# A change to a kernel

A Trainium2 kernel in raw Bass. Each change is traced through the code before it is run; then its result is given, and at the end why.

## The inputs

From the reference program:

~~~python
kernel_name = 'mk_gnn_resnorm_d2_gnn_r8_2baa54'
~~~

The reference program's inputs, by name, type and shape:

~~~text
x: float32 [12500, 128]
src: int32 [412500]
dst: int32 [412500]
edge_attr_4: float32 [412500, 4]
edge_attr_64: float32 [412500, 64]
node_vec1: float32 [12500, 1]
L0_gnn_W1: float32 [128, 128]
L0_gnn_b1: float32 [128]
L0_gnn_W2: float32 [128, 128]
L0_gnn_b2: float32 [128]
L1_gnn_W_sc0: float32 [32, 32]
L1_gnn_W_sc1: float32 [32, 32]
L1_gnn_W_l1_0: float32 [32, 32]
L1_gnn_W_l1_1: float32 [32, 32]
L1_gnn_W_fc1: float32 [64, 64]
L1_gnn_W_fc2: float32 [64, 128]
L1_gnn_W_l2_A0: float32 [32, 32]
L1_gnn_W_l2_B0: float32 [32, 32]
L1_gnn_W_l2_C1: float32 [32, 32]
L1_gnn_W_l2_D1: float32 [32, 32]
L1_gnn_W_l3_A: float32 [32, 1]
L1_gnn_W_l3_B: float32 [32, 1]
~~~

## The kernel

This version passes the check below. Parts that the changes do not touch are left out, as marked.

~~~python
from contextlib import ExitStack
import numpy as np
import concourse.bass as bass
from concourse import mybir
from concourse.alu_op_type import AluOpType as ALU
ACT = mybir.ActivationFunctionType
AX = mybir.AxisListType
F32 = mybir.dt.float32
BF16 = mybir.dt.bfloat16
I32 = mybir.dt.int32
P = 128
N = 12500
E = 412500
D = 128
MUL = 32
ES = 64
NB = -(-N // P)
TAIL = N - (NB - 1) * P
T = 8
GE = P * T
NG = -(-E // GE)
SLOTS = 4
FAR = 1 << 14
HP = 125
HC = E // HP
HT = 22
NCH = HC // HT
# ... lines 28 to 38 stand in the diff
TAU_C = float(np.float32(2 * np.pi - TAU_A - TAU_B))
def split_groups(engine, body):
    rounds = NG // SLOTS
    for g in range(SLOTS):
        body(g, g, 0)
    with engine.Fori(1, rounds) as r:
        for s in range(SLOTS):
            body(r * SLOTS + s, s, r)
    for g in range(rounds * SLOTS, NG):
        body(g, g % SLOTS, rounds)
def node_steps(engine, body):
    full = [P] * QB
    body(0, 0, full)
    body(1, 1, full)
    with engine.Fori(1, NQ // 2) as h:
# ... lines 54 to 59 stand in the diff
                 dram[bass.ds(step * (QB * P), QB * P), :].rearrange("(s p) d -> p s d", p=P))]
    out = []
    for j, n in enumerate(blocks):
        r0 = (step * QB + j) * P
        out.append((slice(0, n), slice(j, j + 1), dram[r0:r0 + n, :].rearrange("(s p) d -> p s d", s=1)))
    return out
def later(g, n):
    return not isinstance(g, int) or g >= n
def worked_out(engine, reg, value):
    if isinstance(value, int):
        return value
    engine.reg_mov(reg, value)
    return reg
class Bounds:
    def __init__(self, engine, name, c):
        self.engine, self.c = engine, c
        self.pairs = [[engine.alloc_register(f"{name}_{p}{i}") for i in range(4)] for p in "ab"]
    def load(self, g, pair):
        self.engine.load(self.pairs[pair], self.c.bounds[0:1, bass.ds(g * 2, 4)])
    def load_next(self, g, slot):
        if slot % 2 == 1 and (not isinstance(g, int) or g + 1 < NG):
            self.load(g + 1, (slot // 2 + 1) % 2)
    def of(self, slot):
        pair = self.pairs[slot // 2]
        return pair[slot % 2 * 2], pair[slot % 2 * 2 + 1]
def constants(nc, c, w):
    ctx = ExitStack()
    with ctx:
        def sb(name, shape, dt=F32):
            return ctx.enter_context(nc.sbuf_tensor(name, shape, dt))
        def sem(name):
            return ctx.enter_context(nc.semaphore(name))
# ... lines 92 to 102 left out
        w_ad = sb("w_ad", [P, MUL])
        w_bc = sb("w_bc", [P, MUL])
# ... lines 105 to 110 left out
        with nc.Block() as block:
            @block.gpsimd
            def _(pool):
                pool.iota(iota_i[:], [[1, P]], base=0, channel_multiplier=0).then_inc(iotas, 1)
                pool.iota(col_i[:], [[1, 1]], base=0, channel_multiplier=1).then_inc(iotas, 1)
                pool.iota(vec_i[:], [[1, 3], [3, MUL]], base=MUL, channel_multiplier=-1).then_inc(iotas, 1)
                pool.iota(quad_i[:], [[-MUL, 4]], base=0, channel_multiplier=1).then_inc(iotas, 1)
            @block.sync
            def _(sp):
                def load(dst, src):
                    n_loads[0] += 1
                    sp.dma_start(dst, src).then_inc(loaded, 16)
# ... lines 123 to 134 left out
                for k in range(3):
                    rows = slice(MUL * (k + 1), MUL * (k + 2))
# ... lines 137 to 148 left out
            def _(dve):
# ... lines 150 to 167 left out
                for k in range(3):
                    at = MUL * (k + 1)
# ... lines 170 to 183 left out
    ctx = ExitStack()
    with ctx:
        def sb(name, shape, dt=F32):
            return ctx.enter_context(nc.sbuf_tensor(name, shape, dt))
        def sem(name):
            return ctx.enter_context(nc.semaphore(name))
# ... lines 190 to 195 left out
        base = sb("bt_base", [P, TC])
        landed = sem("bt_landed")
        step = sem("bt_step")
        stored = sem("bt_stored")
# ... lines 200 to 233 left out
    ctx = ExitStack()
    with ctx:
        def sb(name, shape, dt=F32):
            return ctx.enter_context(nc.sbuf_tensor(name, shape, dt))
        def sem(name):
            return ctx.enter_context(nc.semaphore(name))
# ... lines 240 to 249 left out
        root = sb("h_root", [P, NB])
        counts = ctx.enter_context(nc.psum_tensor("h_counts", [NB, 512], F32))
        turned = ctx.enter_context(nc.psum_tensor("h_turned", [P, 512], F32))
# ... lines 253 to 257 left out
        turned_ready = sem("h_turned_ready")
        degree_ready = sem("h_degree_ready")
        root_ready = sem("h_root_ready")
        with nc.Block() as block:
            @block.sync
            def _(sp):
                sp.dma_start(src_i[:], src.rearrange("(p c) -> p c", p=HP)).then_inc(landed, 16)
                sp.wait_ge(split, 1)
                sp.dma_start(vec_rows[0:NB - 1, :],
                             node_vec[0:(NB - 1) * P, :].rearrange("(b p) e -> b (p e)", p=P)).then_inc(landed, 16)
                sp.dma_start(vec_rows[NB - 1:NB, 0:TAIL],
                             node_vec[(NB - 1) * P:N, :].rearrange("(b p) e -> b (p e)", b=1)).then_inc(landed, 16)
            @block.gpsimd
            def _(pool):
                pool.memset(vec_rows[96:NB, :], 0.0).then_inc(split, 1)
# ... lines 273 to 303 left out
            def _(act):
                act.wait_ge(degree_ready, 1)
                act.activation(root[:], degree[:], ACT.Sqrt).then_inc(root_ready, 1)
# ... lines 307 to 326 left out
    ctx = ExitStack()
    with ctx:
        xin = ctx.enter_context(nc.sbuf_tensor("s_in", [P, 2, QB, D], F32))
        out = ctx.enter_context(nc.sbuf_tensor("s_out", [P, 2, QB, D], F32))
        landed = [ctx.enter_context(nc.semaphore(f"s_landed{i}")) for i in range(2)]
        stored = [ctx.enter_context(nc.semaphore(f"s_stored{i}")) for i in range(2)]
        tail = ctx.enter_context(nc.semaphore("s_tail"))
# ... lines 334 to 336 left out
            def _(sp):
                def body(i, b, blocks):
                    if later(i, 2):
                        sp.wait_ge(scaled, i - 1)
                    for p, s, rows in rows_of(x, i, blocks):
                        sp.dma_start(xin[p, b, s], rows).then_inc(tail if blocks[-1] < P else landed[b], 16)
                node_steps(sp, body)
# ... lines 344 to 359 left out
                def body(i, b, blocks):
                    act.wait_ge(scaled, i + 1)
                    for p, s, rows in rows_of(table, i, blocks):
                        act.dma_start(rows, out[p, b, s]).then_inc(stored[b], 16)
# ... lines 364 to 367 left out
def convolve_edges(nc, c, name, table, edges, acc, degree_row):
    ctx = ExitStack()
    with ctx:
        def sb(n, shape, dt=F32):
            return ctx.enter_context(nc.sbuf_tensor(f"{name}_{n}", shape, dt))
        def ps(n):
            return ctx.enter_context(nc.psum_tensor(f"{name}_{n}", [P, 512], F32))
        def sem(n):
            return ctx.enter_context(nc.semaphore(f"{name}_{n}"))
        ends = sb("ends", [P, SLOTS, 2 * T], I32)
        rows = sb("rows", [P, SLOTS, T, D])
# ... lines 379 to 391 left out
        with nc.Block() as block:
# ... lines 393 to 468 left out
            def _(pe):
# ... lines 470 to 473 left out
                def body(g, slot, r):
# ... lines 475 to 477 left out
                    with pe.Fori(first, past):
                        pe.wait_ge(rows_landed[slot], rows_due)
                        pe.wait_ge(hot_ready, visits)
                        for t in range(T):
                            mm = pe.matmul(sums[:, 0:P], rows[:, slot, t, :], hot[:, t, :],
                                           start=t == 0, stop=t == T - 1)
                            if degree_row is not None:
                                mm = pe.matmul(counts[0:1, 0:P], c.one_row[:], hot[:, t, :],
# ... lines 486 to 489 left out
def inward_degrees(nc, c, degree_row, degree_dram):
    ctx = ExitStack()
    with ctx:
        rows = ctx.enter_context(nc.sbuf_tensor("i_rows", [NB, P], F32))
        degree = ctx.enter_context(nc.sbuf_tensor("i_degree", [P, NB], F32))
        root = ctx.enter_context(nc.sbuf_tensor("i_root", [P, NB], F32))
        turned = ctx.enter_context(nc.psum_tensor("i_turned", [P, 512], F32))
        stored, landed, turned_ready, degree_ready, root_ready, din_ready = [
            ctx.enter_context(nc.semaphore("i_" + n))
            for n in ("stored", "landed", "turned_ready", "degree_ready", "root_ready", "din_ready")]
        with nc.Block() as block:
            @block.sync
            def _(sp):
                sp.dma_start(degree_dram.rearrange("(a b) p -> a (b p)", a=1),
                             degree_row[0:1, 0:NB, :].rearrange("a b p -> a (b p)")).then_inc(stored, 16)
                sp.wait_ge(stored, 16)
                sp.dma_start(rows[:], degree_dram).then_inc(landed, 16)
            @block.tensor
            def _(pe):
                pe.wait_ge(landed, 16)
                pe.transpose(turned[:, 0:NB], rows[:], c.ident[0:NB, 0:NB]).then_inc(turned_ready, 1)
            @block.scalar
            def _(act):
                act.wait_ge(degree_ready, 1)
                act.activation(root[:], degree[:], ACT.Sqrt).then_inc(root_ready, 1)
            @block.vector
            def _(dve):
                dve.wait_ge(turned_ready, 1)
                dve.tensor_scalar(degree[:], turned[:, 0:NB], 1.0, None, ALU.max).then_inc(degree_ready, 1)
                dve.wait_ge(root_ready, 1)
                dve.reciprocal(c.din[:], root[:]).then_inc(din_ready, 1)
                dve.wait_ge(din_ready, 1)
                dve.tensor_tensor(c.dinout[:], c.din[:], c.dout[:], ALU.mult)
def first_nodes(nc, c, acc, table):
    ctx = ExitStack()
    with ctx:
        agg = ctx.enter_context(nc.sbuf_tensor("n1_agg", [P, 2, QB, P], F32))
        bias = ctx.enter_context(nc.sbuf_tensor("n1_bias", [P, 2, QB, D], F32))
        out = ctx.enter_context(nc.sbuf_tensor("n1_out", [P, 2, QB, D], F32))
        prod = [ctx.enter_context(nc.psum_tensor(f"n1_prod{b}", [P, QB, D], F32)) for b in range(2)]
        agg_ready, prod_ready, bias_ready, made = [
            ctx.enter_context(nc.semaphore("n1_" + n)) for n in ("agg_ready", "prod_ready", "bias_ready", "made")]
        stored = [ctx.enter_context(nc.semaphore(f"n1_stored{i}")) for i in range(2)]
        with nc.Block() as block:
            @block.scalar
            def _(act):
                def body(i, b, blocks):
                    if later(i, 2):
                        act.wait_ge(prod_ready, i - 1)
                    act.activation(agg[:, b, 0:len(blocks)], acc[:, bass.ds(i * QB, len(blocks)), :],
                                   ACT.Copy).then_inc(agg_ready, 1)
                node_steps(act, body)
            @block.tensor
            def _(pe):
                def body(i, b, blocks):
                    pe.wait_ge(agg_ready, i + 1)
                    if later(i, 2):
                        pe.wait_ge(made, i - 1)
                    for j, n in enumerate(blocks):
                        mm = pe.matmul(prod[b][0:n, j, :], agg[:, b, j, 0:n], c.w1[:], start=True, stop=True)
                    mm.then_inc(prod_ready, 1)
                node_steps(pe, body)
            @block.vector
            def _(dve):
                def body(i, b, blocks):
                    if later(i, 2):
                        dve.wait_ge(stored[b], (i - b) * 8)
                        dve.wait_ge(made, i - 1)
                    for j, n in enumerate(blocks):
                        last = dve.tensor_scalar(bias[0:n, b, j], c.b1[0:n], c.dout[0:n, bass.ds(i * QB + j, 1)],
                                                 None, ALU.mult)
                    last.then_inc(bias_ready, 1)
                    dve.wait_ge(bias_ready, i + 1)
                    dve.wait_ge(prod_ready, i + 1)
                    for j, n in enumerate(blocks):
                        last = dve.scalar_tensor_tensor(out[0:n, b, j], prod[b][0:n, j, :],
                                                        c.dinout[0:n, bass.ds(i * QB + j, 1)], bias[0:n, b, j],
                                                        ALU.mult, ALU.add)
                    last.then_inc(made, 1)
                node_steps(dve, body)
            @block.sync
            def _(sp):
                def body(i, b, blocks):
                    sp.wait_ge(made, i + 1)
                    for p, s, rows in rows_of(table, i, blocks):
                        sp.dma_start(rows, out[p, b, s]).then_inc(stored[b], 16)
                node_steps(sp, body)
                for b in range(2):
                    sp.wait_ge(stored[b], 16 * stores_of(b))
# ... lines 579 to 617 stand in the diff
        def sb(n, shape):
            return ctx.enter_context(nc.sbuf_tensor("n2_" + n, shape, F32))
        def sem(n):
# ... lines 621 to 738 stand in the diff
        def sb(n, shape, dt=F32):
            return ctx.enter_context(nc.sbuf_tensor("t_" + n, shape, dt))
        def ps(n, shape=(P, 512)):
            return ctx.enter_context(nc.psum_tensor("t_" + n, list(shape), F32))
        def sem(n):
            return ctx.enter_context(nc.semaphore("t_" + n))
        ends = sb("ends", [P, SLOTS, 2 * T], I32)
        attrs = sb("attrs", [P, SLOTS, T, 4])
        scal = sb("scal", [P, SLOTS, T * ES])
        rows = sb("rows", [P, SLOTS, T, D])
        scal_t = sb("scal_t", [P, T // 2 * P])
        hidden = sb("hidden", [P, T // 2 * P])
        ad = sb("ad", [P, 2, T, 2 * MUL])
        cg = sb("cg", [P, T, MUL])
        ge = sb("ge", [P, T, 3, MUL])
# ... lines 754 to 761 left out
        turned = ps("turned")
# ... lines 763 to 770 left out
        turned_ready, scal_t_ready, layer1_ready, hidden_ready, weight_ready, msg_ready, chain_sem = [
            sem(n) for n in ("turned_ready", "scal_t_ready", "layer1_ready", "hidden_ready", "weight_ready",
                             "msg_ready", "chain")]
        ad_ready = sem("ad_ready")
        with nc.Block() as block:
            @block.sync
            def _(sp):
                past_reg, landed_reg = sp.alloc_register("t_sp_past"), sp.alloc_register("t_sp_landed")
                def body(g, slot, r):
                    at = g * GE if not isinstance(g, int) else min(g * GE, E - GE)
                    if later(g, SLOTS):
                        past = worked_out(sp, past_reg, g - (SLOTS - 1))
                        landed = worked_out(sp, landed_reg, r * (16 * T))
                        sp.wait_ge(turned_ready, past)
# ... lines 785 to 814 left out
            def _(act):
                def turn(g):
                    act.wait_ge(turned_ready, g + 1)
                    if later(g, 1):
                        act.wait_ge(layer1_ready, g)
                    act.activation(scal_t[:], turned[:], ACT.Copy).then_inc(scal_t_ready, 1)
# ... lines 821 to 825 left out
                def scale_ad(g, slot, r):
# ... lines 827 to 830 left out
                    for t in range(T):
                        mul = act.activation(ad[:, slot % 2, t], weight[slot % 2][:, t, 0:2 * MUL], ACT.Copy,
                                             scale=attrs[:, slot, t, 0:1])
# ... lines 834 to 839 left out
                def body(g, slot, r):
                    if not isinstance(g, int) or g + 2 < NG:
                        turn(g + 2)
                    if not isinstance(g, int) or g + 1 < NG:
                        scale_ad(g + 1, (slot + 1) % SLOTS, r + (slot + 1) // SLOTS)
                    if not isinstance(g, int) or g + 2 < NG:
                        hide(g + 2)
                split_groups(act, body)
            @block.tensor
            def _(pe):
# ... lines 850 to 866 left out
                def layer_2(g, b):
# ... lines 868 to 870 left out
                    for j in range(T // 2):
                        mm = pe.matmul(weight[b][:, 2 * j:2 * j + 2, :], hidden[:, j * P:(j + 1) * P],
# ... lines 873 to 879 left out
                def body(g, slot, r):
# ... lines 881 to 889 left out
                    with pe.Fori(first, past):
# ... lines 891 to 895 left out
                        for t in range(T):
                            mm = pe.matmul(sums[:, P:2 * P], msg_bc[:, slot % 2, t, :], hot[:, t, :],
# ... lines 898 to 902 left out
            def _(dve):
# ... lines 904 to 916 left out
                LINKS = 5
                def add_sums():
                    at = dve.snap(before, min_val=0, max_val=NB)
# ... lines 920 to 924 left out
                def messages(g, slot, r):
# ... lines 926 to 931 left out
                    base = g * LINKS
# ... lines 933 to 937 left out
                    dve.tensor_tensor(ge[:], g1, e1[:, :, :, None].to_broadcast(wide), ALU.mult
                                      ).then_inc(chain_sem, 1)
                    dve.wait_ge(ad_ready, g + 1)
                    dve.tensor_tensor(cg[:], w[:, :, 2 * MUL:3 * MUL], g0, ALU.mult).then_inc(chain_sem, 1)
                    dve.tensor_tensor(msg_ad[:, b, :, MUL:D].rearrange("p t (k u) -> p t k u", k=3),
                                      ad[:, b, :, None, MUL:2 * MUL].to_broadcast(wide), g1, ALU.mult)
                    dve.tensor_tensor(msg_ad[:, b, :, 0:MUL], ad[:, b, :, 0:MUL], g0, ALU.mult
                                      ).then_inc(chain_sem, 1)
                    bounds.load_next(g, slot)
                    dve.wait_ge(chain_sem, base + 3)
                    dve.tensor_tensor(dot[:], ge[:, :, 0], ge[:, :, 1], ALU.add).then_inc(chain_sem, 1)
                    dve.tensor_tensor(msg_bc[:, b, :, MUL:D].rearrange("p t (k u) -> p t k u", k=3),
                                      cg[:, :, None, :].to_broadcast(wide),
                                      e1[:, :, :, None].to_broadcast(wide), ALU.mult)
                    dve.wait_ge(chain_sem, base + 4)
                    dve.tensor_tensor(dot3[:], dot[:], ge[:, :, 2], ALU.add).then_inc(chain_sem, 1)
                    dve.wait_ge(chain_sem, base + 5)
                    dve.tensor_tensor(msg_bc[:, b, :, 0:MUL], w[:, :, 3 * MUL:4 * MUL], dot3[:], ALU.mult
                                      ).then_inc(msg_ready, 1)
                def body(g, slot, r):
# ... lines 958 to 961 left out
                    dve.tensor_scalar(rel[:], ends[:, slot, T:2 * T], c.base[:, bass.ds(g, 1)], None,
                                      ALU.subtract).then_inc(rel_ready, 1)
                    dve.reg_add(rels, rels, 1)
                    with dve.Fori(first, past) as blk:
# ... lines 966 to 968 left out
                                          rel[:, :, None].to_broadcast([P, T, P]), ALU.is_equal
                                          ).then_inc(hot_ready, 1)
                        dve.reg_add(visits, visits, 1)
                        dve.reg_add(rels, rels, 1)
                        dve.reg_mov(before, blk)
                        dve.wait_ge(hot_ready, visits)
                        dve.tensor_scalar(rel[:], rel[:], float(-P), None, ALU.add).then_inc(rel_ready, 1)
                    dve.sem_inc(groups_past, 1)
                split_groups(dve, body)
                add_sums()
def last_nodes(nc, c, acc_ad, acc_bc, x1_dram, skip_dram, out_dram):
    ctx = ExitStack()
    with ctx:
        def sb(n, shape):
# ... lines 983 to 1109 stand in the diff
    bounds_dram = dram("bounds_dram", [TC * P, 2], I32)
    base_dram = dram("base_dram", [TC * P])
    degree_dram = dram("degree_dram", [NB, P])
    table_0, table_1, table_2 = (dram(f"table_{i}", [N, D]) for i in range(3))
    x1_dram = dram("x1_dram", [N, D])
    skip_dram = dram("skip_dram", [N, D])
    class Kept:
        pass
    ctx = ExitStack()
    with ctx:
        def sb(name, shape, dt=F32):
            return ctx.enter_context(nc.sbuf_tensor(name, shape, dt))
        c = Kept()
        c.iota = sb("c_iota", [P, P])
        c.ident = sb("c_ident", [P, P])
# ... lines 1125 to 1127 left out
        c.w_node = sb("c_w_node", [D, 2 * D])
        c.w_ad, c.w_bc = sb("c_w_ad", [P, D + 1]), sb("c_w_bc", [P, D + 1])
# ... lines 1130 to 1132 left out
        c.base = sb("c_base", [P, TC * P])
        c.node_vec = sb("c_node_vec", [P, NB])
# ... lines 1135 to 1137 left out
        source_degrees(nc, c, src, node_vec)
        scaled_table(nc, c, x, table_0)
        with nc.sbuf_tensor("acc_0", [D, NB + 1, P], F32) as acc:
            with nc.sbuf_tensor("degree_row", [1, NB + 1, P], F32) as degree_row:
# ... lines 1142 to 1146 left out
        with nc.sbuf_tensor("acc_ad", [D, NB + 1, P], F32) as acc_ad, \
                nc.sbuf_tensor("acc_bc", [D, NB + 1, P], F32) as acc_bc:
# ... lines 1149 to 1153 left out
def kernel(**inputs):
# ... lines 1155 to 1175 left out
    node_vec = given("node_vec1", inputs["node_vec1"])
# ... lines 1177 to 1181 left out
~~~

## The check

Each version is built for the chip and then run in the instruction-level simulator with its race detector on. The run must end, and the outputs must be finite and agree with the reference within bounds. A version can fail by a data race, a semaphore race, a deadlock, NaN or inf, wrong values, a read of memory that it has not written, or a refusal by the build. The simulator fills memory that was never written with NaN and refuses most reads of bytes that still belong to an earlier tile.

## Change 1, to the kernel above

~~~diff
--- before.py
+++ after.py
@@ -28,11 +28,13 @@
 TC = -(-NG // P)
 QB = 4
 NQ = (NB - 1) // QB
+PEELED = 8
 EPS = 1e-5
 K_MSG = 1.679 / 8.0 / 4.0 / 8.0
 K_DOT = K_MSG / 3.0 ** 0.5
 K_F = 1.0 / 32.0 ** 0.5
 PI = float(np.pi)
+SINE_END = 3.1415925
 ROUND = 1.5 * 2.0 ** 23
 TAU_A = 6.28125
 TAU_B = float(np.float32(np.floor((2 * np.pi - TAU_A) * 2.0 ** 21) / 2.0 ** 21))
@@ -54,6 +56,19 @@
         for j in range(2):
             body(h * 2 + j, j, full)
     body(NQ, NQ % 2, [P] * (NB - 1 - NQ * QB) + [TAIL])
+def staged_steps(engine, stages):
+    def round_of(i, parity):
+        for k, stage in enumerate(stages):
+            if stage is not None and (not isinstance(i, int) or 0 <= i - k <= NQ):
+                last = isinstance(i, int) and i - k == NQ
+                stage(i - k, (parity - k) % 2, [P] * (NB - 1 - NQ * QB) + [TAIL] if last else [P] * QB)
+    for i in range(PEELED):
+        round_of(i, i % 2)
+    with engine.Fori(PEELED // 2, NQ // 2) as h:
+        for j in range(2):
+            round_of(h * 2 + j, j)
+    for i in range(NQ, NQ + len(stages)):
+        round_of(i, i % 2)
 def rows_of(dram, step, blocks):
     if blocks[-1] == P:
         return [(slice(0, P), slice(0, len(blocks)),
@@ -579,39 +594,47 @@
 def stores_of(b):
     steps = (NQ - b + 1) // 2
     return steps + (NB - NQ * QB if NQ % 2 == b else 0)
-class Chain:
-    def __init__(self, engine, sem, base):
-        self.engine, self.sem, self.base, self.n = engine, sem, base, 0
-    def link(self, ins, reg=None, met=None):
-        self.n += 1
-        ins.then_inc(self.sem, 1)
-        value = self.base + self.n
-        if met is not None:
-            value = worked_out(self.engine, reg, value)
-            self.engine.wait_ge(met, 1)
-        self.engine.wait_ge(self.sem, value)
-def layernorm(dve, chain, c, y, out, s, blocks, var_ready, root_ready, step):
-    for j, n in enumerate(blocks):
-        last = dve.bn_stats(s.stats[0:n, j, :], y[0:n, j])
-    chain.link(last, s.reg, s.eps_ready)
-    for j, n in enumerate(blocks):
-        last = dve.bn_aggr(s.mean_var[0:n, j, :], s.stats[0:n, j, :])
-    last.then_inc(var_ready, 1)
-    dve.wait_ge(root_ready, step + 1)
-    chain.link(dve.reciprocal(s.rstd[:, 0:len(blocks)], s.root[:, 0:len(blocks)]))
-    for j, n in enumerate(blocks):
-        last = dve.tensor_scalar(out[0:n, j], y[0:n, j], s.mean_var[0:n, j, 0:1], s.rstd[0:n, j:j + 1],
-                                 ALU.subtract, ALU.mult)
-    return last
 class Norm:
     def __init__(self, nc, ctx, name):
         sb = lambda n, shape: ctx.enter_context(nc.sbuf_tensor(name + n, shape, F32))
         self.stats = sb("stats", [P, QB, 6])
-        self.mean_var = sb("mean_var", [P, QB, 2])
-        self.root = sb("root", [P, QB])
-        self.rstd = sb("rstd", [P, QB])
+        self.mean_var = sb("mean_var", [P, 2, QB, 2])
+        self.root = sb("root", [P, 2, QB])
+        self.rstd = sb("rstd", [P, 2, QB])
         self.eps = sb("eps", [P, 1])
-        self.reg = nc.vector.alloc_register(name + "chain_value")
+        self.reg = nc.vector.alloc_register(name + "stats_due")
+    def semaphores(self, sem):
+        self.set_up, self.stats_ready, self.var_ready, self.root_ready, self.rstd_ready = [
+            sem(n) for n in ("norm_set_up", "stats_ready", "var_ready", "root_ready", "rstd_ready")]
+    def clear(self, dve):
+        dve.memset(self.eps[:], EPS)
+        dve.memset(self.mean_var[:], 0.0).then_inc(self.set_up, 1)
+        dve.wait_ge(self.set_up, 1)
+    def statistics(self, dve, y, i, b, blocks):
+        for j, n in enumerate(blocks):
+            last = dve.bn_stats(self.stats[0:n, j, :], y[0:n, j])
+        last.then_inc(self.stats_ready, 1)
+        due = worked_out(dve, self.reg, i + 1)
+        dve.wait_ge(self.set_up, 1)
+        dve.wait_ge(self.stats_ready, due)
+        for j, n in enumerate(blocks):
+            last = dve.bn_aggr(self.mean_var[0:n, b, j, :], self.stats[0:n, j, :])
+        last.then_inc(self.var_ready, 1)
+    def take_root(self, act, i, b, blocks):
+        act.wait_ge(self.var_ready, i + 1)
+        if later(i, 2):
+            act.wait_ge(self.rstd_ready, i - 1)
+        act.activation(self.root[:, b, 0:len(blocks)], self.mean_var[:, b, 0:len(blocks), 1], ACT.Sqrt,
+                       bias=self.eps[:, 0:1]).then_inc(self.root_ready, 1)
+    def invert_root(self, dve, i, b, blocks):
+        dve.wait_ge(self.root_ready, i + 1)
+        dve.reciprocal(self.rstd[:, b, 0:len(blocks)], self.root[:, b, 0:len(blocks)]).then_inc(self.rstd_ready, 1)
+    def apply(self, dve, y, out, i, b, blocks):
+        dve.wait_ge(self.rstd_ready, i + 1)
+        for j, n in enumerate(blocks):
+            last = dve.tensor_scalar(out[0:n, j], y[0:n, j], self.mean_var[0:n, b, j, 0:1], self.rstd[0:n, b, j:j + 1],
+                                     ALU.subtract, ALU.mult)
+        return last
 def second_nodes(nc, c, x, acc, x1_dram, table, skip_dram):
     ctx = ExitStack()
     with ctx:
@@ -621,118 +644,125 @@
             return ctx.enter_context(nc.semaphore("n2_" + n))
         agg = sb("agg", [P, 2, QB, P])
         xin = sb("xin", [P, 2, QB, D])
-        y = sb("y", [P, QB, D])
+        h = sb("h", [P, QB, D])
+        y = sb("y", [P, 2, QB, D])
         x1 = sb("x1", [P, 2, QB, D])
         x1t = sb("x1t", [P, 2, QB, P])
         feat = sb("feat", [P, 2, QB, 2 * D])
         s = Norm(nc, ctx, "n2_")
-        s.eps_ready = sem("eps_ready")
         prod = [ctx.enter_context(nc.psum_tensor(f"n2_prod{b}", [P, QB, D], F32)) for b in range(2)]
         turned = ctx.enter_context(nc.psum_tensor("n2_turned", [P, QB, P], F32))
-        both = [ctx.enter_context(nc.psum_tensor(f"n2_both{h}", [P, 2, 2 * D], F32)) for h in range(2)]
-        agg_ready, prod_ready, chain_sem, var_ready, root_ready, x1_ready, turned_ready, x1t_ready = [
-            sem(n) for n in ("agg_ready", "prod_ready", "chain", "var_ready", "root_ready", "x1_ready",
-                             "turned_ready", "x1t_ready")]
-        both_ready, feat_ready, eps_ready, tail = sem("both_ready"), sem("feat_ready"), s.eps_ready, sem("tail")
+        both = [ctx.enter_context(nc.psum_tensor(f"n2_both{b}", [P, QB, 2 * D], F32)) for b in range(2)]
+        agg_ready, prod_ready, chain_sem, y_ready, x1_ready, turned_ready, x1t_ready, both_ready, feat_ready, tail = [
+            sem(n) for n in ("agg_ready", "prod_ready", "chain", "y_ready", "x1_ready", "turned_ready",
+                             "x1t_ready", "both_ready", "feat_ready", "tail")]
+        s.semaphores(sem)
         landed = [sem(f"landed{i}") for i in range(2)]
-        stored = [sem(f"stored{i}") for i in range(2)]
-        LINKS = 4
+        x1_stored = [sem(f"x1_stored{i}") for i in range(2)]
+        feat_stored = [sem(f"feat_stored{i}") for i in range(2)]
         with nc.Block() as block:
             @block.sync
             def _(sp):
-                def body(i, b, blocks):
-                    if later(i, 2):
-                        sp.wait_ge(x1_ready, i - 1)
+                def load(i, b, blocks):
+                    if later(i, 2):
+                        sp.wait_ge(y_ready, i - 1)
                     for p, sl, rows in rows_of(x, i, blocks):
                         sp.dma_start(xin[p, b, sl], rows).then_inc(tail if blocks[-1] < P else landed[b], 16)
-                node_steps(sp, body)
-            @block.gpsimd
-            def _(pool):
-                def body(i, b, blocks):
-                    pool.wait_ge(eps_ready, 1)
-                    pool.wait_ge(x1_ready, i + 1)
+                def store_x1(i, b, blocks):
+                    sp.wait_ge(x1_ready, i + 1)
                     for p, sl, rows in rows_of(x1_dram, i, blocks):
-                        pool.dma_start(rows, x1[p, b, sl]).then_inc(stored[b], 16)
-                    pool.wait_ge(eps_ready, 1)
-                    pool.wait_ge(feat_ready, i + 1)
-                    for p, sl, rows in rows_of(table, i, blocks):
-                        pool.dma_start(rows, feat[p, b, sl, 0:D]).then_inc(stored[b], 16)
-                    for p, sl, rows in rows_of(skip_dram, i, blocks):
-                        pool.dma_start(rows, feat[p, b, sl, D:2 * D]).then_inc(stored[b], 16)
-                node_steps(pool, body)
+                        sp.dma_start(rows, x1[p, b, sl]).then_inc(x1_stored[b], 16)
+                def store_features(i, b, blocks):
+                    sp.wait_ge(feat_ready, i + 1)
+                    for dram, cols in ((table, slice(0, D)), (skip_dram, slice(D, 2 * D))):
+                        for p, sl, rows in rows_of(dram, i, blocks):
+                            sp.dma_start(rows, feat[p, b, sl, cols]).then_inc(feat_stored[b], 16)
+                staged_steps(sp, [load, None, store_x1, None, None, store_features])
                 for b in range(2):
-                    pool.wait_ge(stored[b], 48 * stores_of(b))
+                    sp.wait_ge(x1_stored[b], 16 * stores_of(b))
+                    sp.wait_ge(feat_stored[b], 32 * stores_of(b))
             @block.scalar
             def _(act):
-                act.wait_ge(eps_ready, 1)
-                def body(i, b, blocks):
-                    k = len(blocks)
+                act.wait_ge(s.set_up, 1)
+                def stage_sums(i, b, blocks):
                     if later(i, 2):
                         act.wait_ge(prod_ready, i - 1)
-                    act.activation(agg[:, b, 0:k], acc[:, bass.ds(i * QB, k), :], ACT.Copy).then_inc(agg_ready, 1)
-                    act.wait_ge(var_ready, i + 1)
-                    if later(i, 1):
-                        act.wait_ge(x1_ready, i)
-                    act.activation(s.root[:, 0:k], s.mean_var[:, 0:k, 1], ACT.Sqrt, bias=s.eps[:, 0:1]
-                                   ).then_inc(root_ready, 1)
+                    act.activation(agg[:, b, 0:len(blocks)], acc[:, bass.ds(i * QB, len(blocks)), :], ACT.Copy
+                                   ).then_inc(agg_ready, 1)
+                def turn(i, b, blocks):
                     act.wait_ge(turned_ready, i + 1)
                     if later(i, 2):
                         act.wait_ge(both_ready, i - 1)
-                    act.activation(x1t[:, b, 0:k], turned[:, 0:k], ACT.Copy).then_inc(x1t_ready, 1)
-                node_steps(act, body)
+                    act.activation(x1t[:, b, 0:len(blocks)], turned[:, 0:len(blocks)], ACT.Copy
+                                   ).then_inc(x1t_ready, 1)
+                def scale_features(i, b, blocks):
+                    act.wait_ge(both_ready, i + 1)
+                    if later(i, 2):
+                        act.wait_ge(feat_stored[b], (i - b) * 16)
+                    for j, n in enumerate(blocks):
+                        last = act.activation(feat[0:n, b, j], both[b][0:n, j, :], ACT.Copy,
+                                              scale=c.node_vec[0:n, bass.ds(i * QB + j, 1)])
+                    last.then_inc(feat_ready, 1)
+                staged_steps(act, [stage_sums, lambda i, b, blocks: s.take_root(act, i, b, blocks), turn, None,
+                                   scale_features])
             @block.tensor
             def _(pe):
-                def body(i, b, blocks):
+                def convolve(i, b, blocks):
                     pe.wait_ge(agg_ready, i + 1)
+                    if later(i, 2):
+                        pe.wait_ge(y_ready, i - 1)
                     for j, n in enumerate(blocks):
                         mm = pe.matmul(prod[b][0:n, j, :], agg[:, b, j, 0:n], c.w2[:], start=True, stop=True)
                     mm.then_inc(prod_ready, 1)
+                def turn(i, b, blocks):
                     pe.wait_ge(x1_ready, i + 1)
                     if later(i, 1):
                         pe.wait_ge(x1t_ready, i)
                     for j, n in enumerate(blocks):
                         mm = pe.transpose(turned[:, j, 0:n], x1[0:n, b, j], c.ident[0:n, 0:n])
                     mm.then_inc(turned_ready, 1)
+                def features(i, b, blocks):
                     pe.wait_ge(x1t_ready, i + 1)
-                    if later(i, 1):
-                        pe.wait_ge(feat_ready, i)
+                    if later(i, 2):
+                        pe.wait_ge(feat_ready, i - 1)
                     for j, n in enumerate(blocks):
-                        mm = pe.matmul(both[j // 2][0:n, j % 2, :], x1t[:, b, j, 0:n], c.w_node[:],
-                                       start=True, stop=True)
+                        mm = pe.matmul(both[b][0:n, j, :], x1t[:, b, j, 0:n], c.w_node[:], start=True, stop=True)
                     mm.then_inc(both_ready, 1)
-                node_steps(pe, body)
+                pe.wait_ge(s.set_up, 1)
+                staged_steps(pe, [convolve, None, turn, features])
             @block.vector
             def _(dve):
-                dve.memset(s.eps[:], EPS)
-                dve.memset(s.mean_var[:], 0.0)
-                dve.memset(turned[:], 0.0).then_inc(eps_ready, 1)
-                dve.wait_ge(eps_ready, 1)
-                def body(i, b, blocks):
-                    chain = Chain(dve, chain_sem, i * LINKS)
+                dve.memset(turned[:], 0.0)
+                s.clear(dve)
+                def residual(i, b, blocks):
                     if blocks[-1] < P:
                         dve.wait_ge(tail, 16 * len(blocks))
                     else:
                         dve.wait_ge(landed[b], (i - b) * 8 + 16)
                     dve.wait_ge(prod_ready, i + 1)
+                    if later(i, 1):
+                        dve.wait_ge(y_ready, i)
                     for j, n in enumerate(blocks):
-                        last = dve.scalar_tensor_tensor(y[0:n, j], prod[b][0:n, j, :],
+                        last = dve.scalar_tensor_tensor(h[0:n, j], prod[b][0:n, j, :],
                                                         c.din[0:n, bass.ds(i * QB + j, 1)], c.b2[0:n],
                                                         ALU.mult, ALU.add)
-                    chain.link(last)
+                    last.then_inc(chain_sem, 1)
+                    dve.wait_ge(chain_sem, i + 1)
+                    if later(i, 2):
+                        dve.wait_ge(x1_ready, i - 1)
                     for j, n in enumerate(blocks):
-                        last = dve.tensor_tensor(y[0:n, j], y[0:n, j], xin[0:n, b, j], ALU.add)
-                    chain.link(last)
-                    if later(i, 2):
-                        dve.wait_ge(stored[b], (i - b) * 24)
-                    layernorm(dve, chain, c, y, x1[:, b], s, blocks, var_ready, root_ready, i
-                              ).then_inc(x1_ready, 1)
-                    dve.wait_ge(both_ready, i + 1)
-                    for j, n in enumerate(blocks):
-                        last = dve.tensor_scalar(feat[0:n, b, j], both[j // 2][0:n, j % 2, :],
-                                                 c.node_vec[0:n, bass.ds(i * QB + j, 1)], None, ALU.mult)
-                    last.then_inc(feat_ready, 1)
-                    assert chain.n == LINKS
-                node_steps(dve, body)
+                        last = dve.tensor_tensor(y[0:n, b, j], h[0:n, j], xin[0:n, b, j], ALU.add)
+                    last.then_inc(y_ready, 1)
+                    dve.wait_ge(s.set_up, 1)
+                    dve.wait_ge(y_ready, i + 1)
+                    s.statistics(dve, y[:, b], i, b, blocks)
+                def normalise(i, b, blocks):
+                    s.invert_root(dve, i, b, blocks)
+                    if later(i, 2):
+                        dve.wait_ge(turned_ready, i - 1)
+                        dve.wait_ge(x1_stored[b], (i - b) * 8)
+                    s.apply(dve, y[:, b], x1[:, b], i, b, blocks).then_inc(x1_ready, 1)
+                staged_steps(dve, [residual, normalise])
 def product_edges(nc, c, table, edges, attr, scalars, acc_ad, acc_bc):
     ctx = ExitStack()
     with ctx:
@@ -983,127 +1013,125 @@
             return ctx.enter_context(nc.sbuf_tensor("n3_" + n, shape, F32))
         def sem(n):
             return ctx.enter_context(nc.semaphore("n3_" + n))
+        W = D + 1
         agg = sb("agg", [P, 2, 2, QB, P])
         x1 = sb("x1", [P, 2, QB, D])
         skip = sb("skip", [P, 2, QB, D])
-        y = sb("y", [P, QB, D])
-        z = sb("z", [P, QB, D])
+        mix = sb("mix", [P, QB, D])
+        y = sb("y", [P, 2, QB, D])
         out = sb("out", [P, 2, QB, D])
-        ang = sb("ang", [P, QB])
-        turns = sb("turns", [P, QB])
-        whole = sb("whole", [P, QB])
-        r1 = sb("r1", [P, QB])
-        r2 = sb("r2", [P, QB])
-        r3 = sb("r3", [P, QB])
-        fold = sb("fold", [P, QB])
-        args = sb("args", [P, 2, QB])
-        trig = sb("trig", [P, 2, QB])
-        sin_a = sb("sin_a", [P, QB])
+        raw, angle, turns, whole, r1, r2, r3, fold, cos_arg, sin_arg, cos, sin, sin_vec = [
+            sb(n, [P, NB]) for n in ("raw", "angle", "turns", "whole", "r1", "r2", "r3", "fold", "cos_arg",
+                                     "sin_arg", "cos", "sin", "sin_vec")]
         s = Norm(nc, ctx, "n3_")
-        s.eps_ready = sem("eps_ready")
         conv = [ctx.enter_context(nc.psum_tensor(f"n3_conv{b}", [P, 2, 512], F32)) for b in range(2)]
-        agg_ready, conv_ready, chain_sem, args_ready, trig_ready, var_ready, root_ready, out_ready, tail = [
-            sem(n) for n in ("agg_ready", "conv_ready", "chain", "args_ready", "trig_ready", "var_ready",
-                             "root_ready", "out_ready", "tail")]
-        eps_ready = s.eps_ready
+        agg_ready, conv_ready, conv_kept, angles, trig_ready, mix_ready, y_ready, out_ready, tail = [
+            sem(n) for n in ("agg_ready", "conv_ready", "conv_kept", "angles", "trig_ready", "mix_ready",
+                             "y_ready", "out_ready", "tail")]
+        s.semaphores(sem)
         landed = [sem(f"landed{i}") for i in range(2)]
         stored = [sem(f"stored{i}") for i in range(2)]
-        W = D + 1
-        LINKS = 14
-        def conv_of(b, j):
-            return conv[b][:, j // 2, (j % 2) * W:(j % 2) * W + W]
         with nc.Block() as block:
             @block.sync
             def _(sp):
-                def body(i, b, blocks):
-                    if later(i, 2):
-                        sp.wait_ge(out_ready, i - 1)
+                def load(i, b, blocks):
+                    if later(i, 2):
+                        sp.wait_ge(y_ready, i - 1)
                     for dst, src in ((x1, x1_dram), (skip, skip_dram)):
                         for p, sl, rows in rows_of(src, i, blocks):
                             sp.dma_start(dst[p, b, sl], rows).then_inc(tail if blocks[-1] < P else landed[b], 16)
-                node_steps(sp, body)
-            @block.gpsimd
-            def _(pool):
-                def body(i, b, blocks):
-                    pool.wait_ge(eps_ready, 1)
-                    pool.wait_ge(out_ready, i + 1)
+                def store(i, b, blocks):
+                    sp.wait_ge(out_ready, i + 1)
                     for p, sl, rows in rows_of(out_dram, i, blocks):
-                        pool.dma_start(rows, out[p, b, sl]).then_inc(stored[b], 16)
-                node_steps(pool, body)
+                        sp.dma_start(rows, out[p, b, sl]).then_inc(stored[b], 16)
+                staged_steps(sp, [load, None, store])
                 for b in range(2):
-                    pool.wait_ge(stored[b], 16 * stores_of(b))
+                    sp.wait_ge(stored[b], 16 * stores_of(b))
             @block.scalar
             def _(act):
-                act.wait_ge(eps_ready, 1)
-                def body(i, b, blocks):
+                def stage_sums(i, b, blocks):
                     k = len(blocks)
                     if later(i, 2):
                         act.wait_ge(conv_ready, i - 1)
                     act.activation(agg[:, b, 0, 0:k], acc_ad[:, bass.ds(i * QB, k), :], ACT.Copy)
                     act.activation(agg[:, b, 1, 0:k], acc_bc[:, bass.ds(i * QB, k), :], ACT.Copy
                                    ).then_inc(agg_ready, 1)
-                    act.wait_ge(args_ready, i + 1)
-                    act.activation(trig[:], args[:], ACT.Sin).then_inc(trig_ready, 1)
-                    act.wait_ge(var_ready, i + 1)
-                    act.activation(s.root[:, 0:k], s.mean_var[:, 0:k, 1], ACT.Sqrt, bias=s.eps[:, 0:1]
-                                   ).then_inc(root_ready, 1)
-                node_steps(act, body)
+                node_steps(act, stage_sums)
+                act.wait_ge(angles, 9)
+                act.activation(cos[:], cos_arg[:], ACT.Sin).then_inc(trig_ready, 1)
+                act.activation(sin[:], sin_arg[:], ACT.Sin).then_inc(trig_ready, 1)
+                act.wait_ge(s.set_up, 1)
+                staged_steps(act, [None, lambda i, b, blocks: s.take_root(act, i, b, blocks)])
             @block.tensor
             def _(pe):
                 def body(i, b, blocks):
                     pe.wait_ge(agg_ready, i + 1)
                     if later(i, 2):
-                        pe.wait_ge(out_ready, i - 1)
+                        pe.wait_ge(conv_kept, i - 1)
                     for j, n in enumerate(blocks):
-                        pe.matmul(conv_of(b, j)[0:n], agg[:, b, 0, j, 0:n], c.w_ad[:], start=True, stop=False)
-                        mm = pe.matmul(conv_of(b, j)[0:n], agg[:, b, 1, j, 0:n], c.w_bc[:], start=False, stop=True)
+                        to = conv[b][0:n, j // 2, (j % 2) * W:(j % 2 + 1) * W]
+                        pe.matmul(to, agg[:, b, 0, j, 0:n], c.w_ad[:], start=True, stop=False)
+                        mm = pe.matmul(to, agg[:, b, 1, j, 0:n], c.w_bc[:], start=False, stop=True)
                     mm.then_inc(conv_ready, 1)
                 node_steps(pe, body)
             @block.vector
             def _(dve):
-                dve.memset(s.eps[:], EPS)
-                dve.memset(s.mean_var[:], 0.0)
-                dve.memset(ang[:], 0.0).then_inc(eps_ready, 1)
-                dve.wait_ge(eps_ready, 1)
-                def body(i, b, blocks):
-                    chain = Chain(dve, chain_sem, i * LINKS)
+                dve.memset(raw[:], 0.0)
+                s.clear(dve)
+                def keep(i, b, blocks):
+                    dve.wait_ge(conv_ready, i + 1)
+                    pairs = [(j, 2, P) for j in range(0, QB, 2)] if blocks[-1] == P else [
+                        (j, 1, n) for j, n in enumerate(blocks)]
+                    for j, k, n in pairs:
+                        both = conv[b][0:n, j // 2, (j % 2) * W:(j % 2 + k) * W].rearrange("p (k w) -> p k w", k=k)
+                        dve.tensor_copy(acc_ad[0:n, bass.ds(i * QB + j, k), :], both[:, :, 0:D])
+                        last = dve.tensor_copy(raw[0:n, bass.ds(i * QB + j, k)], both[:, :, D])
+                    last.then_inc(conv_kept, 1)
+                node_steps(dve, keep)
+                dve.wait_ge(conv_kept, NQ + 1)
+                def link(n, ins):
+                    ins.then_inc(angles, 1)
+                    dve.wait_ge(angles, n)
+                link(1, dve.tensor_tensor(angle[:], raw[:], c.node_vec[:], ALU.mult))
+                link(2, dve.tensor_scalar(turns[:], angle[:], 1.0 / (2 * PI), ROUND, ALU.mult, ALU.add))
+                link(3, dve.tensor_scalar(whole[:], turns[:], -ROUND, None, ALU.add))
+                link(4, dve.scalar_tensor_tensor(r1[:], whole[:], -TAU_A, angle[:], ALU.mult, ALU.add))
+                link(5, dve.scalar_tensor_tensor(r2[:], whole[:], -TAU_B, r1[:], ALU.mult, ALU.add))
+                link(6, dve.scalar_tensor_tensor(r3[:], whole[:], -TAU_C, r2[:], ALU.mult, ALU.add))
+                link(7, dve.scalar_tensor_tensor(fold[:], r3[:], -1.0, r3[:], ALU.mult, ALU.max))
+                link(8, dve.tensor_scalar(cos_arg[:], fold[:], -1.0, PI / 2, ALU.mult, ALU.add))
+                link(9, dve.tensor_scalar(sin_arg[:], r3[:], SINE_END, -SINE_END, ALU.min, ALU.max))
+                dve.wait_ge(trig_ready, 2)
+                link(10, dve.tensor_tensor(sin_vec[:], sin[:], c.node_vec[:], ALU.mult))
+                def residual(i, b, blocks):
                     if blocks[-1] < P:
                         dve.wait_ge(tail, 32 * len(blocks))
                     else:
                         dve.wait_ge(landed[b], (i - b) * 16 + 32)
-                    dve.wait_ge(conv_ready, i + 1)
+                    if later(i, 1):
+                        dve.wait_ge(y_ready, i)
                     for j, n in enumerate(blocks):
-                        last = dve.tensor_scalar(ang[0:n, j:j + 1], conv_of(b, j)[0:n, D:W],
-                                                 c.node_vec[0:n, bass.ds(i * QB + j, 1)], None, ALU.mult)
-                    chain.link(last)
-                    chain.link(dve.tensor_scalar(turns[:], ang[:], 1.0 / (2 * PI), ROUND, ALU.mult, ALU.add))
-                    chain.link(dve.tensor_scalar(whole[:], turns[:], -ROUND, None, ALU.add))
-                    chain.link(dve.scalar_tensor_tensor(r1[:], whole[:], -TAU_A, ang[:], ALU.mult, ALU.add))
-                    chain.link(dve.scalar_tensor_tensor(r2[:], whole[:], -TAU_B, r1[:], ALU.mult, ALU.add))
-                    chain.link(dve.scalar_tensor_tensor(r3[:], whole[:], -TAU_C, r2[:], ALU.mult, ALU.add))
-                    chain.link(dve.scalar_tensor_tensor(fold[:], r3[:], -1.0, r3[:], ALU.mult, ALU.max))
-                    chain.link(dve.tensor_scalar(args[:, 1], fold[:], -1.0, PI / 2, ALU.mult, ALU.add))
-                    dve.tensor_scalar(args[:, 0], r3[:], float(np.float32(3.1415925)), float(np.float32(-3.1415925)),
-                                      ALU.min, ALU.max).then_inc(args_ready, 1)
-                    dve.wait_ge(trig_ready, i + 1)
+                        last = dve.scalar_tensor_tensor(mix[0:n, j], skip[0:n, b, j],
+                                                        cos[0:n, bass.ds(i * QB + j, 1)], x1[0:n, b, j],
+                                                        ALU.mult, ALU.add)
+                    last.then_inc(mix_ready, 1)
+                    dve.wait_ge(mix_ready, i + 1)
+                    if later(i, 2):
+                        dve.wait_ge(out_ready, i - 1)
                     for j, n in enumerate(blocks):
-                        dve.scalar_tensor_tensor(y[0:n, j], skip[0:n, b, j], trig[0:n, 1, j:j + 1], x1[0:n, b, j],
-                                                 ALU.mult, ALU.add)
-                        last = dve.tensor_scalar(sin_a[0:n, j:j + 1], trig[0:n, 0, j:j + 1],
-                                                 c.node_vec[0:n, bass.ds(i * QB + j, 1)], None, ALU.mult)
-                    chain.link(last)
-                    for j, n in enumerate(blocks):
-                        last = dve.scalar_tensor_tensor(z[0:n, j], conv_of(b, j)[0:n, 0:D], sin_a[0:n, j:j + 1],
-                                                        y[0:n, j], ALU.mult, ALU.add)
-                    chain.link(last)
+                        at = bass.ds(i * QB + j, 1)
+                        last = dve.scalar_tensor_tensor(y[0:n, b, j], acc_ad[0:n, at, :].rearrange("p a d -> p (a d)"),
+                                                        sin_vec[0:n, at], mix[0:n, j], ALU.mult, ALU.add)
+                    last.then_inc(y_ready, 1)
+                    dve.wait_ge(s.set_up, 1)
+                    dve.wait_ge(y_ready, i + 1)
+                    s.statistics(dve, y[:, b], i, b, blocks)
+                def normalise(i, b, blocks):
+                    s.invert_root(dve, i, b, blocks)
                     if later(i, 2):
                         dve.wait_ge(stored[b], (i - b) * 8)
-                    chain.link(layernorm(dve, chain, c, z, out[:, b], s, blocks, var_ready, root_ready, i))
-                    dve.sem_inc(out_ready, 1)
-                    chain.n += 1
-                    dve.sem_inc(chain_sem, 1)
-                    assert chain.n == LINKS, chain.n
-                node_steps(dve, body)
+                    s.apply(dve, y[:, b], out[:, b], i, b, blocks).then_inc(out_ready, 1)
+                staged_steps(dve, [residual, normalise])
 def gnn_kernel(nc, x, edges, dst_groups, src, attr, scalars, node_vec, w, out):
     def dram(name, shape, dt=F32):
         return nc.dram_tensor(name, shape, dt, kind="Internal").ap()
~~~

### Trace

1. Hunks in order.
 - Constants: `PEELED = 8`, `SINE_END`.
 - `staged_steps`: a software-pipelined loop.
 - `Chain` and `layernorm` are removed. `Norm` gains two-deep `mean_var`, `root`, `rstd`, five semaphores and per-stage methods.
 - `second_nodes`: new `h`, two-deep `y`, `both` with two banks per parity, stores moved from GpSimd to SP, feature scaling moved from VectorE to ScalarE, new `y_ready`, `x1_stored`, `feat_stored`.
 - `last_nodes`: convolution results are kept in `acc_ad` and `raw`, angles are computed once over [P, NB], then a pipelined residual and norm; stores also move to SP.

2. Trip counts. NB = 98, TAIL = 84, NQ = 97 // 4 = 24. Steps 0..23 have four full blocks; step 24 has [128, 84] and b = 0. `staged_steps` runs rounds 0..7 in Python, 8..23 in `Fori(4, 12)`, then 24..24+len(stages)-1. With six stages the end is round 29, where `i - k` = 24 for k = 5. In the loop the smallest step is 8 - 5 = 3 and the largest is 23, so `later(expr, 2)` being true is right and no loop step needs the short block list. Parity `(parity - k) % 2` equals the parity of the step.

3. Does the new stage order deadlock in `second_nodes`? In round i VectorE runs residual(i), then normalise(i-1).
 - residual(i) needs convolve(i), which needs stage_sums(i). Before that, ScalarE must finish round i-1: take_root(i-2), turn(i-3), scale_features(i-5).
 - turn(i-3) needs PE turn(i-3) of round i-1, which needs normalise(i-3), VectorE round i-2.
 - scale_features(i-5) needs features(i-5), PE round i-2, and the stores of step i-7, SP round i-2.
 - normalise(i-1) needs take_root(i-1), which stands behind stage_sums(i) and needs only statistics(i-1).
 - It also needs `x1_stored` of step i-3, issued by SP in round i-1.
 Every edge goes to an earlier round or to earlier work of the same round. In the drain rounds the absent stages only drop edges. No cycle.

4. DMA counts in `second_nodes`. `landed[b]` gets 16 per full step; step 23 waits (23-1)*8+16 = 192 = 12*16. Step 24 waits `tail` 32, from two DMAs. `x1_stored[b]` before step i expects (i-b)*8: step 4 waits 32, steps 0 and 2. `feat_stored` has 32 per step and waits (i-b)*16: step 4 waits 64. Final values use `stores_of(0)` = 12+2 = 14 and `stores_of(1)` = 12; step 24 gives two x1 stores and four feature stores, so 224 and 448 are met. Can a later DMA fill an earlier wait? The Trainium skill's DMA page warns that mixed completions can satisfy partial counts. store_x1(i) starts after `x1_ready` i+1, and apply(i) already waited for the store of i-2. load(i+2) starts after `y_ready` i+1. scale_features(i) likewise waited for the stores of i-2. Each wait is a full total with nothing newer in flight.

5. Buffer reuse.
 - `h`: residual(i) waits `y_ready` i, after the add of i-1 read it; its own read follows `chain_sem` i+1.
 - `y[b]`: rewritten after `dve.wait_ge(x1_ready, i - 1)`, so apply(i-2) has finished.
 - `xin[b]`: reload waits `y_ready` i-1.
 - `prod[b]`: convolve waits `y_ready` i-1, which stands behind the reads of step i-2.
 - `x1[b]`: both the transpose and the store of i-2 are waited on.
 - `x1t[b]`: `both_ready` i-1. `turned`: `x1t_ready` i. `feat[b]`: `feat_stored`.

6. `stats` is still single. Does bn_stats(i) overwrite it under bn_aggr(i-1)? Nothing waits on `var_ready` on VectorE. Before `statistics`, however, `dve.wait_ge(y_ready, i + 1)` waits for a tensor add issued after that bn_aggr on a queue the PSUM page calls strict FIFO, so the older reader has ended. `stats_ready` orders the read after the write.

7. `mean_var[b]`: bn_aggr(i) comes after `x1_ready` i-1, and apply(i-2) follows `root_ready` i-1, so both readers of step i-2 are done. `root[b]` waits `rstd_ready` i-1. `rstd[b]`: reciprocal(i) in round i+1 follows residual(i+1)'s wait on `x1_ready` i; in round 25 step 22's apply was waited on in round 24. Step 24's root reads all 128 partitions of two columns; those not written by it hold earlier values or the zero memset.

8. PSUM space and banks. `prod` 2, `turned` 1, `both` 2 x 4 KiB = 4 banks: 7 of 8. Each features matmul writes 256 fp32, 1 KiB, two per bank, never crossing; each is `start=True, stop=True`, so clearing bits loses no sum. ScalarE reads `both[b]` while PE writes the other parity; the same parity waits `feat_ready` i-1. The memset of `turned` precedes `set_up`, on which both PE and ScalarE wait before their loops.

9. Feature scale: Copy with a [n,1] `scale` matches the ACTIVATE operand form on the ScalarE page, and `scale_ad` already uses it. It reads PSUM and writes SBUF, both permitted. SBUF grows little beside one 50688-byte accumulator.

10. `last_nodes` keep phase. `acc_ad` is overwritten in place: does ScalarE still need it? keep(i) waits `conv_ready` i+1, implying `agg_ready` i+1, so the copies of blocks 4i..4i+3 are over; other steps use other blocks. Shapes: W = 129; `0:258` gives [P,2,129], copied to [P,2,128] and [P,2]. Tail pairs are (0,1,128) and (1,1,84), columns 0:129 and 129:258. Two outputs share a bank, but group j finishes its `w_bc` matmul before j+1 starts. `conv[b]` reuse waits `conv_kept` i-1.

11. Whole-width angles: `raw` column 97 keeps zero in partitions 84..127 from the memset. `c.node_vec` is now read there too. The fill is partly left out; the printed `pool.memset(vec_rows[96:NB, :], 0.0)` before the tail row's load supplies zeros for that source. The transfer into `c.node_vec` is unseen. `angles` reaches 9 before the sines, `trig_ready` reaches 2 before link 10. The cosine argument lies in about [-pi/2, pi/2] and the sine is clamped, with the old formulas.

12. Pipelined tail: `landed` has 32 per step, waited as (i-b)*16+32; `tail` waits 64 for four DMAs. y = acc_ad * (sin * node_vec) + (skip * cos + x1), the old algebra. `mix` is guarded by `y_ready` i, `y[b]` by `out_ready` i-1, `out[b]` by `stored` (i-b)*8. SP load(2) waits `y_ready` 1, which no SP store feeds. ScalarE reaches roots only after the angles, and the angles need only convolutions. No cycle.

13. No fault was followed to failure. The riskiest access is the in-place write of `acc_ad`, closed by `dve.wait_ge(conv_ready, i + 1)`; next is single `stats`, closed by the `y_ready` wait. What stays open is the unseen fill of `c.node_vec` and builder limits on registers for the added expressions. The forecast is that the version passes.

Verdict before the run: it passes the check (chance of passing: 82 in 100).

### Result

The version passed the check.

## Why change 1 passed

A near version failed with a data race:

~~~text
RaceCondition: Single-core race (core 0)
WRITE(n2_rstd) without proper synchronization with prior op READ(n2_rstd) which is DVE instruction #5480, but this WRITE is only synchronized with DVE instructions through #5479.
[cut]
~~~

From that version to this one:

~~~diff
--- before.py
+++ after.py
@@ -601,5 +601,5 @@
         self.mean_var = sb("mean_var", [P, 2, QB, 2])
         self.root = sb("root", [P, 2, QB])
-        self.rstd = sb("rstd", [P, QB])
+        self.rstd = sb("rstd", [P, 2, QB])
         self.eps = sb("eps", [P, 1])
         self.reg = nc.vector.alloc_register(name + "stats_due")
@@ -629,9 +629,9 @@
     def invert_root(self, dve, i, b, blocks):
         dve.wait_ge(self.root_ready, i + 1)
-        dve.reciprocal(self.rstd[:, 0:len(blocks)], self.root[:, b, 0:len(blocks)]).then_inc(self.rstd_ready, 1)
+        dve.reciprocal(self.rstd[:, b, 0:len(blocks)], self.root[:, b, 0:len(blocks)]).then_inc(self.rstd_ready, 1)
     def apply(self, dve, y, out, i, b, blocks):
         dve.wait_ge(self.rstd_ready, i + 1)
         for j, n in enumerate(blocks):
-            last = dve.tensor_scalar(out[0:n, j], y[0:n, j], self.mean_var[0:n, b, j, 0:1], self.rstd[0:n, j:j + 1],
+            last = dve.tensor_scalar(out[0:n, j], y[0:n, j], self.mean_var[0:n, b, j, 0:1], self.rstd[0:n, b, j:j + 1],
                                      ALU.subtract, ALU.mult)
         return last
~~~

The tightest place is the drain of `staged_steps`. VectorE runs `[residual, normalise]`, so round 25 has no `residual(25)` (NQ = 24) and holds only `normalise(24)`.

In earlier rounds `residual(i+1)` waits `x1_ready` for i, which covers `apply(i-1)` before `reciprocal(i)`. A single `rstd` would therefore be safe there. In round 25 that wait is gone: `invert_root(24)` waits only for `root_ready` 25. That wait leads back through `take_root(24)` to statistics issued before `apply(23)`. Nothing awaited orders `apply(23)`'s reads before the reciprocal's write.

This fits the near version's message: a WRITE of `n2_rstd` not synchronised with DVE READ #5480. The pair is likely `reciprocal(24)` against the first read in `apply(23)`, #5479 being the last synchronised instruction; the message does not name the steps.

The printed line `self.rstd = sb("rstd", [P, 2, QB])`, indexed by `b`, puts step 24 in half 0. Its last reader is `apply(22)`, already covered by `residual(24)`'s `dve.wait_ge(x1_ready, i - 1)`, value 23.

The deciding rule comes from the message: a DVE compute instruction's write must be synchronised with an earlier DVE compute instruction's read of the same bytes. The near version was run in the simulator alone, so harm on a chip from it is not shown.

The trace in hindsight. Step 7 decided it: "in round 25 step 22's apply was waited on in round 24" is exactly the drain case, recounted as `x1_ready` 23 covering applies 0 to 22. One clause of step 3 is false: `take_root(i-1)` does not need only statistics(i-1), since `act.wait_ge(self.rstd_ready, i - 1)` also makes it wait for reciprocal(i-3). That reciprocal belongs to VectorE round i-2, so the finding of no cycle stands. Recounts agree: 192 and 32 for the load waits, 224 and 448 for the final stores, 7 PSUM banks, 50688 bytes.

Step 13 put the in-place `acc_ad` write and `stats` first, though the near version broke at `rstd`, which step 7 had closed. Step 11 rested on the unseen fill of `c.node_vec`. The pass settles, for the simulator, that doubt and the register doubt of step 13.

To carry over. When a loop is turned into staged rounds, run the drain rounds by hand: a wait inside an earlier stage may guard a later stage's buffer, and it vanishes once that earlier stage has no step left. Check there that each reused buffer's last reader was still awaited.
